# A change to a kernel

A Trainium2 kernel in raw Bass. Each change is traced through the code before it is run; then its result is given, and at the end why.

## The inputs

From the reference program:

~~~python
kernel_name = 'mk_decoder_postln_d1_seqx_r4_ec7d72'
~~~

The reference program's inputs, by name, type and shape:

~~~text
x: float32 [16, 256, 512]
ctx_2048: float32 [16, 256, 512]
L0_attn_Wq: float32 [512, 512]
L0_attn_bq: float32 [512]
L0_attn_Bq: float32 [16, 512]
L0_attn_Aq: float32 [512, 16]
L0_attn_Wk: float32 [512, 512]
L0_attn_bk: float32 [512]
L0_attn_Bk: float32 [16, 512]
L0_attn_Ak: float32 [512, 16]
L0_attn_Wv: float32 [512, 512]
L0_attn_bv: float32 [512]
L0_attn_Bv: float32 [16, 512]
L0_attn_Av: float32 [512, 16]
L0_attn_Wo: float32 [512, 512]
L0_attn_bo: float32 [512]
L0_attn_Bo: float32 [16, 512]
L0_attn_Ao: float32 [512, 16]
L0_xattn_Wq: float32 [256, 256]
L0_xattn_bq: float32 [256]
L0_xattn_Wk: float32 [256, 256]
L0_xattn_bk: float32 [256]
L0_xattn_Wv: float32 [256, 256]
L0_xattn_bv: float32 [256]
L0_xattn_Wo: float32 [256, 256]
L0_xattn_bo: float32 [256]
L0_ffn_w_gating: float32 [2, 512, 2048]
L0_ffn_w_linear: float32 [2048, 512]
~~~

## The kernel

This version passes the check below. Parts that the changes do not touch are left out, as marked.

~~~python
from contextlib import ExitStack
import concourse.bass as bass
from concourse import mybir
F32 = mybir.dt.float32
F32R = mybir.dt.float32r
BF16 = mybir.dt.bfloat16
FP8 = mybir.dt.float8e4
U16 = mybir.dt.uint16
U32 = mybir.dt.uint32
ALU = mybir.AluOpType
ACT = mybir.ActivationFunctionType
AX = mybir.AxisListType
P = 128
NB, L, D = 16, 256, 512
PAIRS = NB // 2
COLS = 2 * L
EPS = 1e-5
SH, SDH, RANK = 16, 32, 16
LORA_SCALE = 8.0 / RANK
S_SCALE = SDH ** -0.5
DC = D // P
SG = P // SDH
PROBS = 5
XH, XK = 16, 16
X_SCALE = XK ** -0.5
CC = L // P
XG = P // XK
TT = D // P
HID = 2048
HT = HID // P
QUARTERS = HID // D
# ... lines 32 to 38 left out
    def wait_ge(self, sem, n):
        if n > self.seen.get(id(sem), 0):
            self.engine.wait_ge(sem, n)
            self.seen[id(sem)] = n
# ... lines 43 to 45 left out
    def sb(self, name, shape, dt):
        return self.ctx.enter_context(self.nc.sbuf_tensor(f"{self.tag}_{name}", shape, dt))
    def ps(self, name, shape=(P, 512), dt=F32):
        return self.ctx.enter_context(self.nc.psum_tensor(f"{self.tag}_{name}", list(shape), dt))
    def sem(self, name):
        return self.ctx.enter_context(self.nc.semaphore(f"{self.tag}_{name}"))
def split3(pe, out, lhs, rhs, first, last):
    pe.matmul(out, lhs[0], rhs[0], start=first, stop=False)
    pe.matmul(out, lhs[1], rhs[0], start=False, stop=False)
    return pe.matmul(out, lhs[0], rhs[1], start=False, stop=last)
def self_attention_phase(nc, a, x1_dram, f, wg_dram, wo_dram):
    ctx = ExitStack()
    with ctx:
# ... lines 59 to 62 left out
        bqk = s.sb("bqk", [P, 2, DC], F32)
        bvb = s.sb("bvb", [P, D], F32)
# ... lines 65 to 67 left out
        mhalf = s.sb("mhalf", [P, 4], F32)
# ... lines 69 to 72 left out
        part = {n: s.sb(f"part_{n}", [P, COLS], F32R) for n in ["qh", "ql", "kh", "kl"]}
        qst = [s.sb(f"qst{n}", [P, SG, COLS], F32R) for n in range(3)]
        kst = [s.sb(f"kst{n}", [P, SG, COLS], F32R) for n in range(3)]
        v = [s.sb(f"v{n}", [P, 4, D], F32) for n in range(2)]
        prob = s.sb("prob", [P, PROBS, 2, L], F32)
        prob_2k = prob[:, 0:4, :, :].rearrange("p a t n -> p a (t n)")
        mneg = s.sb("mneg", [P, 2, 16], F32)
        mrow = s.sb("mrow", [16, 2, P], F32R)
        of = s.sb("of", [P, COLS], F32)
# ... lines 82 to 84 left out
        mv = s.sb("mv", [P, 4, 2], F32)
        rstd = s.sb("rstd", [P, 2, 4], F32)
# ... lines 87 to 89 left out
        pj = [s.ps(f"pj{n}") for n in range(3)]
        mb = [s.ps(f"mb{n}") for n in range(2)]
        eb = [s.ps(f"eb{n}") for n in range(2)]
        od = s.ps("od")
        U = PAIRS * SG
        S = 2 * SG
        MAX_AT, TURN_AT, EXP_AT = S + 2, 2 * S + 2, 2 * S + 5
# ... lines 97 to 110 left out
        slot_of = {job: slots[-1] for job, slots in chunk_slots.items()}
        at = {job: n for n, job in enumerate(chunk_slots)}
        chunks_in, ends_in = {}, {}
        for job, slots in chunk_slots.items():
# ... lines 115 to 119 left out
        m_at = {job: n for n, (_, _, job) in enumerate(sorted(m_order, key=lambda m: m[:2]))}
        SLOTS = range(S * (U + 5))
        s_cst, s_bias = s.sem("cst"), s.sem("bias")
        s_xraw, s_xnat = s.sem("xraw"), s.sem("xnat")
        s_xh, s_xl, s_xbo = s.sem("xh"), s.sem("xl"), s.sem("xbo")
        s_pj, s_pjfree = s.sem("pj"), s.sem("pjfree")
        s_hi = s.sem("hi")
        s_st = [s.sem(f"stack{n}") for n in range(3)]
        s_mb, s_mfree = s.sem("mb"), s.sem("mfree")
        s_row = [s.sem(f"row{n}") for n in range(2)]
        s_e, s_exp, s_av = s.sem("e"), s.sem("exp"), s.sem("av")
        s_rd, s_norm = s.sem("rd"), s.sem("norm")
        s_oh, s_ol = s.sem("oh"), s.sem("ol")
        s_bn, s_mv, s_ve, s_rstd, s_y = (s.sem(n) for n in ["bn", "mv", "ve", "rstd", "y"])
        s_out = s.sem("out")
# ... lines 135 to 138 left out
        f_tiles = [(f["wg"][k, c * P:(c + 1) * P, q * D:(q + 1) * D], wg_dram[q, :, k, c, :])
                   for q in range(QUARTERS) for k in range(2) for c in range(DC)]
# ... lines 141 to 144 left out
        def unit(slot, at_slot, steps=S):
            u, n = divmod(slot - at_slot, S)
            return (u, n) if 0 <= u < U and n < steps else None
# ... lines 148 to 157 left out
        def low_x(pool, wait, p):
            wait.wait_ge(s_xh, p + 1)
            pool.tensor_tensor(xl[:, :, :], xraw[:, :, :], xh[:, :, :].bitcast(F32),
                               ALU.subtract).then_inc(s_xl, 1)
# ... lines 162 to 309 left out
                def values(u, b):
                    wait.wait_ge(s_exp, S * u + SG * (b + 1))
                    wait.wait_ge(s_norm, 2 * u + b)
                    wait.wait_ge(s_pjfree, at["v", u // SG, 2 * b + 1] + 1)
                    for of_ones in (False, True):
                        for t in range(2):
                            for j in range(SG):
                                h = (u % SG) * SG + j
                                lhs = ones[:, :] if of_ones else \
                                    v[(u // SG) % 2][:, 2 * b + t, h * SDH:(h + 1) * SDH]
                                last = pe.matmul(od[32 * j:32 * j + 32, of_ones * L:(of_ones + 1) * L], lhs,
                                                 prob[:, (S * u + SG * b + j) % PROBS, t, :],
                                                 start=(t == 0), stop=(t == 1))
                    last.then_inc(s_av, 1)
# ... lines 324 to 439 left out
def merge_lora(nc, s, a, names, wh, wl, raw, lora_raw, lora, banks, load_xraw, high_x, low_x):
    s_zero, s_lora, s_w = s.sem("zero"), s.sem("lora"), [s.sem(f"wraw{n}") for n in range(4)]
    s_stack, s_rest = s.sem("lstack"), {"b": s.sem("lrestb"), "a": s.sem("lresta")}
    s_pr, s_sum, s_high = s.sem("lpr"), s.sem("lsum"), s.sem("lhigh")
    s_low = {"vector": s.sem("lowd"), "gpsimd": s.sem("lowp")}
    low_block = {"b": 1, "a": 2}
    BLOCK = 32
    TO_POOL = (2, 3)
    def remainder(engine, which, n):
        rows = slice(low_block[which] * BLOCK, low_block[which] * BLOCK + RANK)
        part = lora[which][rows, n, :]
# ... lines 451 to 457 left out
    with nc.Block() as block:
        @block.sync
        def _(sp):
# ... lines 461 to 473 left out
        def _(pe):
# ... lines 475 to 483 left out
        def _(dve):
# ... lines 485 to 498 left out
        def _(pool):
            pool.memset(lora_raw["a"][0:3 * BLOCK], 0.0).then_inc(s_zero, 1)
# ... lines 501 to 509 left out
        def _(act):
            act.wait_ge(s_lora, 16 * 6)
            for n in range(len(names)):
                for which in "ba":
                    act.activation(lora[which][0:3 * BLOCK, n, :], lora_raw[which][0:3 * BLOCK, n, :],
                                   ACT.Copy).then_inc(s_stack, 1)
            for n, name in enumerate(names):
                for c in range(DC):
                    act.wait_ge(s_sum, DC * n + c + 1)
# ... lines 519 to 531 stand in the diff
        names = ["q", "k", "v", "o"]
        groups = XH // XG
        wh = {n: s.sb(f"w{n}h", [P, CC, L], F32R) for n in names}
# ... lines 535 to 615 stand in the diff
            u, n = divmod(slot - at_slot, S)
            return (u, n) if 0 <= u < U and n < steps else None
        def output_half(slot, after):
            halves, left = divmod(slot - OUT_AT - after, S // 2)
            return divmod(halves, 2) if left == 0 and 0 <= halves < 2 * U else None
# ... lines 621 to 639 stand in the diff
            engine.tensor_tensor(xl[:, :, :], x1[b % 4][:, :, :], xh[:, :, :].bitcast(F32),
                                 ALU.subtract).then_inc(s_low, 1)
        def low_c(engine, wait, b):
            wait.wait_ge(s_hi, 2 * b + 2)
            engine.tensor_tensor(cl[:, :, :], craw[:, :, :], ch[:, :, :].bitcast(F32),
                                 ALU.subtract).then_inc(s_low, 1)
        with nc.Block() as block:
            @block.sync
            def _(sp):
                wait = Waits(sp)
# ... lines 650 to 666 stand in the diff
                    if slot == BATCH * 6:
                        wait.wait_ge(s_out[0], 32)
# ... lines 669 to 708 stand in the diff
            def _(pool):
                wait = Waits(pool)
                pool.memset(ident[:, :], 0.0).then_inc(s_id, 1)
                wait.wait_ge(s_id, 1)
# ... lines 713 to 763 stand in the diff
                for n in names:
                    wait.wait_ge(s_w[n], 16)
                    act.activation(wh[n][:, :, :], wraw[n][:, :, :], ACT.Copy).then_inc(s_wh, 1)
# ... lines 767 to 804 stand in the diff
                wait = Waits(pe)
                wait.wait_ge(s_cst, len(constants))
                wait.wait_ge(s_id, 2)
                def project_part(job, i):
# ... lines 809 to 817 left out
                    else:
                        b, t = job[1], job[2]
                        terms = [(slice(0, D), i, [w[name][:, i, t * P:(t + 1) * P] for w in (wh, wl)],
                                  [o[:, b % 2, i, :] for o in (oh, ol)])]
                    if name == "o":
# ... lines 823 to 835 stand in the diff
                    half, t = quad // 4, quad % 4
                    wait.wait_ge(s_exp, S * u + 4 * quad + 4)
                    wait.wait_ge(s_pjfree, at["v", u // 2, 1] + 1)
                    if t == 0:
                        wait.wait_ge(s_oc[1 - half], u + half)
                    for j in range(4):
                        last = pe.matmul(ob[32 * j:32 * j + 32, :],
                                         v[(u // 2) % 2][:, t, half, 4 * (u % 2) + j, :],
# ... lines 844 to 870 stand in the diff
                        wait.wait_ge(s_mfree, max(m - 2, m_at[u, S - 1] + 1))
                        pe.transpose(mb[m % 3][0:32, 0:P], mneg[:, u % 2, :], ident[:, :]).then_inc(s_mb, 1)
                    for job, i in parts_in.get(slot, []):
                        project_part(job, i)
            @block.vector
            def _(dve):
                wait = Waits(dve)
                for tile, value in constants:
                    dve.memset(tile, value).then_inc(s_cst, 1)
                for m, n in enumerate(names):
                    wait.wait_ge(s_wh, m + 1)
                    dve.tensor_tensor(wl[n][:, :, :], wraw[n][:, :, :], wh[n][:, :, :].bitcast(F32),
                                      ALU.subtract).then_inc(s_wl, 1)
# ... lines 884 to 956 stand in the diff
        s = Space(nc, ctx, "ff")
        wg = wg + [s.sb(f"wg{q}", [P, 2, DC, D], BF16) for q in range(len(wg), QUARTERS)]
        wo = s.sb("wo", [P, HT, D], BF16)
        ident = s.sb("ident", [P, P], F32)
        mhalf = s.sb("mhalf", [P, 4], F32)
        x2 = [x2_first] + [s.sb(f"x2_{n}", [P, 4, D], F32) for n in range(1, 3)]
# ... lines 963 to 971 left out
        mv = s.sb("mv", [P, 4, 2], F32)
        rstd = s.sb("rstd", [P, 2, 4], F32)
# ... lines 974 to 977 left out
        s_wo, s_cst = s.sem("wo"), s.sem("cst")
# ... lines 979 to 983 left out
        s_bn, s_mv, s_ve, s_rstd, s_y = (s.sem(n) for n in ["bn", "mv", "ve", "rstd", "y"])
        s_out = [s.sem(f"out{n}") for n in range(3)]
        turns = range(7, 7 + 2 * DC, 2)
        block = ctx.enter_context(nc.Block())
        def rows(dram, p):
            return dram.rearrange("(p t r) n -> p r t n", t=4, r=P)[p]
        @block.sync
        def _(sp):
# ... lines 992 to 1015 left out
        def _(pool):
# ... lines 1017 to 1041 left out
        def _(act):
# ... lines 1043 to 1067 left out
        def _(pe):
# ... lines 1069 to 1077 left out
            def down(p, t):
# ... lines 1079 to 1082 left out
                for h in range(HT):
                    last = pe.matmul(lb[n % 2][:, :], hq[p % 2][:, h, t * P:(t + 1) * P],
# ... lines 1085 to 1088 left out
            for p in range(PAIRS + 1):
                for h in range(HT):
                    n = HT * p + h
                    if p < PAIRS:
# ... lines 1093 to 1095 left out
                        for k, banks, done, free in [(0, gb, s_gb, s_gelu), (1, ub, s_ub, s_prod)]:
                            wait.wait_ge(free, n - 1)
                            for c in range(DC):
                                last = pe.matmul(banks[n % 2][:, :],
# ... lines 1100 to 1108 left out
        def _(dve):
# ... lines 1110 to 1135 left out
            for p in range(PAIRS + 1):
                for h in range(HT):
# ... lines 1138 to 1142 left out
                    if p and h % 4 == 3:
# ... lines 1144 to 1149 left out
                        dve.bn_stats(stats[:, t, :], x).then_inc(s_bn, 1)
                        wait.wait_ge(s_bn, m + 1)
                        dve.bn_aggr(mv[:, t, :], stats[:, t, :]).then_inc(s_mv, 1)
# ... lines 1153 to 1160 left out
    return nc.dram_tensor(name, array.shape, mybir.dt.from_np(array.dtype), kind="ExternalInput").ap()
def kernel(**inputs):
# ... lines 1163 to 1167 left out
    arrays = {}
    def give(name, array):
        return _dram(nc, arrays, name, np.ascontiguousarray(array))
    def rows_by_group(t, heads):
# ... lines 1172 to 1177 stand in the diff
    a = {"x": give("x", x_in.reshape(-1, D)),
         "xT": give("xT", x_in.reshape(PAIRS, COLS, D).transpose(0, 2, 1))}
    lora_a = []
    for n in "qkvo":
# ... lines 1182 to 1187 left out
        lora_a.append(low)
    a["lora_a"] = give("lora_a", np.stack(lora_a, 1))
    a["lora_b"] = give("lora_b", np.stack([inputs[sa + "B" + n] for n in "qkvo"], 1))
    x = {"c": give("c", inputs["ctx_2048"].reshape(-1, D))}
# ... lines 1192 to 1201 stand in the diff
        x["W" + n], x["b" + n] = give("xW" + n, w), give("xb" + n, b)
    out = nc.dram_tensor("out", (NB * L, D), F32, kind="ExternalOutput").ap()
    f = {"wg": give("wg", inputs["L0_ffn_w_gating"]), "wo": give("wo", inputs["L0_ffn_w_linear"])}
    build(nc, a, x, f, out)
    r = run_bass_kernel_spmd(nc, [arrays], core_ids=[0])
    return r.results[0]["out"].reshape(NB, L, D)
def build(nc, a, x, f, out):
    def scratch(name, shape, dt):
# ... lines 1210 to 1215 stand in the diff
    with ExitStack() as ctx:
        s = Space(nc, ctx, "next")
# ... lines 1218 to 1222 stand in the diff
~~~

## The check

Each version is built for the chip and then run in the instruction-level simulator with its race detector on. The run must end, and the outputs must be finite and agree with the reference within bounds. A version can fail by a data race, a semaphore race, a deadlock, NaN or inf, wrong values, a read of memory that it has not written, or a refusal by the build. The simulator fills memory that was never written with NaN and refuses most reads of bytes that still belong to an earlier tile.

## Change 1, to the kernel above

~~~diff
--- before.py
+++ after.py
@@ -519,13 +519,11 @@
                     act.activation(wh[name][:, c, :], raw[n][:, c, :], ACT.Copy).then_inc(s_high, 1)
                 if n == 0:
                     high_x(act, Waits(act), 0)
-Q_PARTS = [0, 0, 0, 1, 1, 2]
-K_PARTS = [0, 1, 2, 0, 1, 0]
-XROWS = XK * len(Q_PARTS)
+XROWS = 3 * XK
 XTILES = XG * TT
 XPROBS = 12
 SPREAD = D * 4 // P
-def cross_attention_phase(nc, a, x1_dram, x2_dram, wg_dram, wg, s_wg, x2_first, s_first):
+def cross_attention_phase(nc, a, x1_dram, x2_dram, inv_dram, wg_dram, wg, s_wg, x2_first, s_first):
     ctx = ExitStack()
     with ctx:
         s = Space(nc, ctx, "xa")
@@ -535,81 +533,84 @@
         wl = {n: s.sb(f"w{n}l", [P, CC, L], F32R) for n in names}
         bqk = s.sb("bqk", [P, 2, 2], F32)
         bo = s.sb("bo", [P, CC], F32)
-        bvb = s.sb("bvb", [P, 2 * L], F32)
+        bv = s.sb("bv", [P, CC], F32)
         ident = s.sb("ident", [P, P], F32)
         mhalf = s.sb("mhalf", [P, CC], F32)
         x1 = [s.sb(f"x1_{n}", [P, CC, D], F32) for n in range(4)]
         craw = s.sb("craw", [P, CC, D], F32)
         xh, xl, ch, cl = (s.sb(n, [P, CC, D], F32R) for n in ["xh", "xl", "ch", "cl"])
-        part = {n: s.sb(f"part_{n}", [P, 3, D], BF16) for n in "qk"}
-        rest = {n: s.sb(f"rest_{n}", [P, D], F32) for n in "qk"}
-        qst = [s.sb(f"qst{n}", [P, XG, D], BF16) for n in range(3)]
-        kst = [s.sb(f"kst{n}", [P, XG, D], BF16) for n in range(3)]
+        raw = {n: s.sb(f"raw_{n}", [P, D], F32) for n in "qk"}
+        part = {n: s.sb(f"part_{n}", [P, 2, D], F32R) for n in "qk"}
+        qst = [s.sb(f"qst{n}", [P, XG // 2, D], F32R) for n in range(3)]
+        kst = [s.sb(f"kst{n}", [P, XG // 2, D], F32R) for n in range(3)]
         v = [s.sb(f"v{n}", [P, TT, 2, XH // 2, 2 * XK], F32) for n in range(2)]
         prob = s.sb("prob", [P, XPROBS, D], F32)
         wraw = {n: prob[:, i, :].rearrange("p (b n) -> p b n", n=L) for i, n in enumerate(names)}
         mneg = s.sb("mneg", [P, 2, 32], F32)
-        mrow = s.sb("mrow", [32, 2, 2, P], BF16)
+        mrow = s.sb("mrow", [32, 2, P], F32R)
         oc = [s.sb(f"oc{n}", [P, D], F32) for n in range(2)]
         sums = s.sb("sums", [P, SPREAD], F32)
-        inv = s.sb("inv", [P, D], F32)
-        den = s.sb("den", [P, D], F32)
+        den = [s.sb(f"den{n}", [P, D], F32) for n in range(2)]
         of = s.sb("of", [P, D], F32)
         oh = s.sb("oh", [P, 2, groups, D], F32R)
         ol = s.sb("ol", [P, 2, groups, D], F32R)
         stats = s.sb("stats", [P, CC, 6], F32)
         mv = s.sb("mv", [P, CC, 2], F32)
-        rstd = s.sb("rstd", [P, 2, CC], F32)
-        pj = [s.ps(f"pj{n}") for n in range(2)]
+        rstd = s.sb("rstd", [P, 3, CC], F32)
+        pj = s.ps("pj")
         mb = [s.ps(f"mb{n}") for n in range(3)]
-        eb = [s.ps(f"eb{n}") for n in range(2)]
+        eb = [s.ps(f"eb{n}") for n in range(3)]
         ob = s.ps("ob")
         U = NB * 2
         S = XTILES
-        MAX_AT, TURN_AT, EXP_AT = S, 2 * S + 2, 2 * S + 10
+        STACK_AT = 20
+        MAX_AT, TURN_AT, EXP_AT = S + 8, 2 * S + 10, 2 * S + 18
         BATCH = 2 * S
         OUT_AT = EXP_AT + 19
         part_slots = {}
         for u in range(U):
-            part_slots["q", u] = [S * u + n for n in ((2, 6), (6, 10))[u % 2]]
-            part_slots["k", u] = [S * u + n for n in ((10, 13), (13, 14))[u % 2]]
+            part_slots["q", u] = [S * u + 2, S * u + 6]
+            part_slots["k", u] = [S * u + 10, S * u + 14]
         for b in range(NB):
-            for t, slots in enumerate([(15, 18), (22, 26)]):
-                part_slots["v", b, t] = [BATCH * b + n for n in slots]
-            for t, slots in enumerate([(-2, 1), (21, 25)]):
-                part_slots["o", b, t] = [BATCH * b + 5 * S + n for n in slots]
+            part_slots["v", b, 0] = [BATCH * b + 26, BATCH * b + 30]
+            part_slots["v", b, 1] = [BATCH * b + 50, BATCH * b + 54]
+            part_slots["o", b, 0] = [BATCH * (b + 2) + 58, BATCH * (b + 2) + 62]
+            part_slots["o", b, 1] = [BATCH * (b + 3) + 18, BATCH * (b + 3) + 22]
         for t in range(CC):
-            part_slots["o", NB - 1, t] = [BATCH * (NB - 1) + 5 * S + n for n in (-14 + t, 1 + t)]
+            part_slots["o", NB - 1, t] = [BATCH * (NB + 1) + n for n in ((26, 48), (50, 51))[t]]
         slot_of = {j: slots[-1] for j, slots in part_slots.items()}
         at = {j: n for n, j in enumerate(sorted(slot_of, key=lambda j: slot_of[j]))}
         parts_in, ends_in = {}, {}
-        for job in sorted(part_slots, key=lambda j: ("qkov".index(j[0]), *j[1:])):
+        for job in part_slots:
             ends_in.setdefault(slot_of[job], []).append(job)
             for i, slot in enumerate(part_slots[job]):
                 parts_in.setdefault(slot, []).append((job, i))
         m_order = [(S * u + MAX_AT + n, 0, (u, n)) for u in range(U) for n in range(S)]
         m_order += [(S * u + TURN_AT, 1, (u, "turn")) for u in range(U)]
         m_at = {job: n for n, (_, _, job) in enumerate(sorted(m_order, key=lambda m: m[:2]))}
-        SLOTS = range(S * (U + 5))
+        SLOTS = range(max(slot_of.values()) + 12)
         s_w = {n: s.sem("w" + n) for n in names}
         s_bias, s_wh, s_wl, s_cst, s_id = (s.sem(n) for n in ["bias", "wh", "wl", "cst", "id"])
+        s_bo, s_boe = s.sem("bo"), s.sem("boe")
         s_x1 = [s.sem(f"x1{n}") for n in range(4)]
         s_c = s.sem("c")
         s_hi, s_low = s.sem("xhi"), s.sem("xlow")
         s_pj, s_pjfree = s.sem("pj"), s.sem("pjfree")
-        s_p1, s_p2, s_p3 = s.sem("p1"), s.sem("p2"), s.sem("p3")
+        s_ph, s_pl = s.sem("ph"), s.sem("pl")
         s_st = [s.sem(f"stack{n}") for n in range(3)]
-        s_mb, s_mfree, s_mrow = s.sem("mb"), s.sem("mfree"), s.sem("mrow")
+        s_mb, s_mfree = s.sem("mb"), s.sem("mfree")
         s_row = [s.sem(f"row{n}") for n in range(2)]
         s_e, s_exp, s_av = s.sem("e"), s.sem("exp"), s.sem("av")
         s_oc = [s.sem("oc0"), s.sem("oc1")]
-        s_sums, s_inv, s_back, s_den = s.sem("sums"), s.sem("inv"), s.sem("back"), s.sem("den")
+        s_zero, s_sums, s_inv, s_back = s.sem("zero"), s.sem("sums"), s.sem("inv"), s.sem("back")
+        s_den = [s.sem("den0"), s.sem("den1")]
         s_o, s_of, s_oh, s_ol = s.sem("o"), s.sem("of"), s.sem("oh"), s.sem("ol")
-        s_bn, s_mv, s_ve, s_rstd, s_y = (s.sem(n) for n in ["bn", "mv", "ve", "rstd", "y"])
+        s_bn, s_mv, s_ve, s_rstd, s_nm, s_y = (s.sem(n) for n in ["bn", "mv", "ve", "rstd", "nm", "y"])
         s_out = [s.sem(f"out{n}") for n in range(4)]
-        constants = [(mhalf[:, :], -0.5), (inv[:, :], 0.0)]
+        constants = [(den[0][:, :], 0.0), (mhalf[:, :], -0.5)]
         constants += [(t[:, :, half, :, (1 - half) * XK:(2 - half) * XK], 1.0)
                       for t in v for half in range(2)]
+        one_rows = [k[side * 64 + 32:side * 64 + 64].bitcast(F32) for k in kst for side in range(2)]
         def rows(dram, b):
             return dram[b * L:(b + 1) * L, :].rearrange("(c r) n -> r c n", r=P)
         def unit(slot, at_slot, steps=S):
@@ -621,19 +622,22 @@
         def batch(slot, at_slot):
             b, left = divmod(slot - at_slot, BATCH)
             return b if left == 0 and 0 <= b < NB else None
-        def load_inputs(sp, wait, b):
+        def load_x(sp, wait, b):
             wait.wait_ge(s_out[b % 4], 32 * (b // 4))
             sp.dma_start(x1[b % 4][:, :, :], rows(x1_dram, b)).then_inc(s_x1[b % 4], 16)
+        def load_c(sp, wait, b):
             wait.wait_ge(s_hi, 2 * b)
             wait.wait_ge(s_low, 2 * b)
             sp.dma_start(craw[:, :, :], rows(a["c"], b)).then_inc(s_c, 16)
         def high_x(act, wait, b):
             wait.wait_ge(s_x1[b % 4], 16 * (b // 4 + 1))
             if b:
-                wait.wait_ge(s_pj, at["k", 2 * b - 1] + 1)
+                wait.wait_ge(s_pj, at["q", 2 * b - 1] + 1)
             act.activation(xh[:, :, :], x1[b % 4][:, :, :], ACT.Copy).then_inc(s_hi, 1)
         def high_c(act, wait, b):
             wait.wait_ge(s_c, 16 * (b + 1))
+            if b:
+                wait.wait_ge(s_pj, at["v", b - 1, 1] + 1)
             act.activation(ch[:, :, :], craw[:, :, :], ACT.Copy).then_inc(s_hi, 1)
         def low_x(engine, wait, b):
             wait.wait_ge(s_hi, 2 * b + 1)
@@ -650,17 +654,71 @@
                 def load_w(n):
                     sp.dma_start(wraw[n][:, :, :], a["W" + n].rearrange("(c r) n -> r c n", r=P))\
                       .then_inc(s_w[n], 16)
+                def stack(name, u):
+                    wait.wait_ge(s_pl, 2 * u + "qk".index(name) + 1)
+                    wait.wait_ge(s_e, S * (u - 2))
+                    dst, order = (qst, (0, 1, 0)) if name == "q" else (kst, (0, 0, 1))
+                    for r, m in enumerate(order):
+                        for side in range(2):
+                            row = side * 64 + r * XK
+                            sp.dma_start(dst[u % 3][row:row + XK].bitcast(F32),
+                                         part[name][side * 64:side * 64 + 64, m, :].bitcast(F32))\
+                              .then_inc(s_st[u % 3], 16)
                 load_w("q")
                 load_w("k")
-                load_inputs(sp, wait, 0)
+                load_x(sp, wait, 0)
+                load_c(sp, wait, 0)
                 load_w("v")
                 load_w("o")
                 sp.dma_start(bqk[:, 0, :], a["bq"]).then_inc(s_bias, 16)
                 sp.dma_start(bqk[:, 1, :], a["bk"]).then_inc(s_bias, 16)
                 sp.dma_start(bo[:, :], a["bo"]).then_inc(s_bias, 16)
-                for t in range(2):
-                    sp.dma_start(bvb[:, t * L:(t + 1) * L], a["bv"].partition_broadcast(P)).then_inc(s_bias, 16)
+                sp.dma_start(bv[:, :], a["bv"]).then_inc(s_bias, 16)
+                wait.wait_ge(s_cst, 1)
+                for half in range(2):
+                    sp.dma_start(inv_dram[half], den[0][0:8, :]).then_inc(s_zero, 16)
+                wait.wait_ge(s_zero, 32)
+                wait.wait_ge(s_id, 2 + len(one_rows))
                 for slot in SLOTS:
+                    if (un := unit(slot, TURN_AT + 1, 1)):
+                        u = un[0]
+                        wait.wait_ge(s_mfree, m_at[u, "turn"] + 1)
+                        for side in range(2):
+                            row = side * 64 + XROWS
+                            sp.dma_start(qst[u % 3][row:row + 1].bitcast(F32).rearrange("p j n -> p (j n)"),
+                                         mrow[side * 16:side * 16 + 16, u % 2, :].bitcast(F32))\
+                              .then_inc(s_row[u % 2], 16)
+                    if (un := output_half(slot, 1)):
+                        u, half = un
+                        wait.wait_ge(s_oc[half], u + 1)
+                        wait.wait_ge(s_back, 16 * (2 * u + half))
+                        sum_rows = oc[half][(1 - half) * XK::2 * XK, :].rearrange("j (s n) -> j s n", n=SPREAD)
+                        sp.dma_start(sums[:, :], sum_rows).then_inc(s_sums, 16)
+                    if (un := output_half(slot, 9)):
+                        u, half = un
+                        wait.wait_ge(s_inv, 2 * u + half + 1)
+                        wait.wait_ge(s_den[half], 16 * u)
+                        sp.dma_start(inv_dram[half][half::2, :].rearrange("j (s n) -> j s n", n=SPREAD),
+                                     sums[:, :]).then_inc(s_back, 16)
+                    if (un := output_half(slot, 14)):
+                        u, half = un
+                        wait.wait_ge(s_back, 16 * (2 * u + half + 1))
+                        wait.wait_ge(s_o, 2 * u + half - 1)
+                        spread = inv_dram[half].rearrange("j (o n) -> j o n", o=1).broadcast_to([8, XK, D])
+                        sp.dma_start(den[half][:, :], spread).then_inc(s_den[half], 16)
+                    if (un := unit(slot, STACK_AT, 1)):
+                        stack("q", un[0])
+                    if (un := unit(slot, STACK_AT + 5, 1)):
+                        stack("k", un[0])
+                    if (b := batch(slot, -40)):
+                        load_c(sp, wait, b)
+                    if (b := batch(slot, -27)):
+                        load_x(sp, wait, b)
+                    for job in ends_in.get(slot - 9, []):
+                        if job[0] == "o":
+                            _, b, t = job
+                            wait.wait_ge(s_y, CC * b + t + 1)
+                            sp.dma_start(rows(x2_dram, b)[:, t, :], x1[b % 4][:, t, :]).then_inc(s_out[b % 4], 16)
                     for q in range(2):
                         if slot == BATCH * (4 + q):
                             sp.dma_start(wg[q][:, :, :, :], wg_dram[q]).then_inc(s_wg[q], 16)
@@ -669,40 +727,6 @@
                         wait.wait_ge(s_out[1], 32)
                         sp.dma_start(x2_first[:, :, :], x2_dram.rearrange("(p t r) n -> p r t n", t=4, r=P)[0])\
                           .then_inc(s_first, 16)
-                    if (un := output_half(slot, 1)):
-                        u, half = un
-                        wait.wait_ge(s_oc[half], u + 1)
-                        wait.wait_ge(s_back, 16 * (2 * u + half))
-                        sum_rows = oc[half][(1 - half) * XK::2 * XK, :].rearrange("j (s n) -> j s n", n=SPREAD)
-                        sp.dma_start(sums[:, :], sum_rows).then_inc(s_sums, 16)
-                    if (un := output_half(slot, 5)):
-                        k = 2 * un[0] + un[1]
-                        wait.wait_ge(s_inv, k + 1)
-                        wait.wait_ge(s_den, k)
-                        sp.dma_start(inv[0::2 * XK, :].rearrange("j (s n) -> j s n", n=SPREAD), sums[:, :])\
-                          .then_inc(s_back, 16)
-                    if (un := unit(slot, TURN_AT + 1, 1)):
-                        u = un[0]
-                        wait.wait_ge(s_mfree, m_at[u, "turn"] + 1)
-                        for r in range(2):
-                            sp.dma_start(qst[u % 3][XROWS + r:XROWS + r + 1].rearrange("p j n -> p (j n)"),
-                                         mrow[:, u % 2, r, :]).then_inc(s_row[u % 2], 16)
-                    for job in ends_in.get(slot - 8, []):
-                        if job[0] in "qk":
-                            name, u = job
-                            wait.wait_ge(s_p3, 2 * u + "qk".index(name) + 1)
-                            wait.wait_ge(s_av, S // 4 * (u - 2))
-                            dst, order = (qst, Q_PARTS) if name == "q" else (kst, K_PARTS)
-                            for r, m in enumerate(order):
-                                sp.dma_start(dst[u % 3][r * XK:(r + 1) * XK], part[name][:, m, :])\
-                                  .then_inc(s_st[u % 3], 16)
-                    if (b := batch(slot, 3 - 2 * S)):
-                        load_inputs(sp, wait, b)
-                    for job in ends_in.get(slot - 7, []):
-                        if job[0] == "o":
-                            _, b, t = job
-                            wait.wait_ge(s_y, CC * b + t + 1)
-                            sp.dma_start(rows(x2_dram, b)[:, t, :], x1[b % 4][:, t, :]).then_inc(s_out[b % 4], 16)
                 for n in range(4):
                     sp.wait_ge(s_out[n], 32 * (NB // 4))
             @block.gpsimd
@@ -713,51 +737,59 @@
                 pool.affine_select(out=ident[:, :], in_=ident[:, :], compare_op=ALU.not_equal,
                                    fill=1.0, base=0, pattern=[[-1, P]], channel_multiplier=1)\
                     .then_inc(s_id, 1)
+                for n, block_of_ones in enumerate(one_rows):
+                    wait.wait_ge(s_id, n + 2)
+                    pool.memset(block_of_ones, 1.0).then_inc(s_id, 1)
+                wait.wait_ge(s_id, 2 + len(one_rows))
                 wait.wait_ge(s_cst, len(constants))
                 for slot in SLOTS:
-                    if 24 <= slot < 27:
-                        st = slot - 24
-                        wait.wait_ge(s_p3, 2)
-                        pool.memset(kst[st][XROWS:XROWS + 2], 1.0).then_inc(s_id, 1)
-                        wait.wait_ge(s_id, 3 + st)
-                    if (un := output_half(slot, 10)):
+                    for job in ends_in.get(slot - 2, []):
+                        if job[0] in "qk":
+                            name, u = job
+                            n = 2 * u + "qk".index(name)
+                            wait.wait_ge(s_pjfree, at[job] + 1)
+                            if u:
+                                wait.wait_ge(s_st[(u - 1) % 3], 192 * ((u - 1) // 3 + 1))
+                            pool.tensor_copy(part[name][:, 0, :], raw[name][:, :]).then_inc(s_ph, 1)
+                            wait.wait_ge(s_ph, n + 1)
+                            pool.tensor_tensor(part[name][:, 1, :], raw[name][:, :],
+                                               part[name][:, 0, :].bitcast(F32), ALU.subtract).then_inc(s_pl, 1)
+                    if (un := output_half(slot, 21)):
                         u, half = un
-                        wait.wait_ge(s_den, 2 * u + half + 1)
-                        pool.tensor_tensor(oc[half][:, :], oc[half][:, :], den[:, :], ALU.mult)\
+                        wait.wait_ge(s_den[half], 16 * (u + 1))
+                        pool.tensor_tensor(oc[half][:, :], oc[half][:, :], den[half][:, :], ALU.mult)\
                             .then_inc(s_o, 1)
-                    if (un := unit(slot, OUT_AT + 27, 1)):
+                    if (un := unit(slot, OUT_AT + 39, 1)):
                         u = un[0]
                         wait.wait_ge(s_o, 2 * u + 2)
                         wait.wait_ge(s_ol, u)
                         pool.tensor_tensor(of[:, :], oc[0][:, :], oc[1][:, :], ALU.add).then_inc(s_of, 1)
-                    if (un := unit(slot, OUT_AT + 30, 1)):
+                    if (un := unit(slot, OUT_AT + 43, 1)):
                         u = un[0]
                         wait.wait_ge(s_oh, u + 1)
                         pool.tensor_tensor(ol[:, u // 2 % 2, u % 2], of[:, :],
                                            oh[:, u // 2 % 2, u % 2].bitcast(F32), ALU.subtract)\
                             .then_inc(s_ol, 1)
+                    if (b := batch(slot, -17)):
+                        low_x(pool, wait, b)
+                    if (b := batch(slot, -8)):
+                        low_c(pool, wait, b)
                     for job in ends_in.get(slot - 3, []):
-                        if job[0] in "qk":
-                            name, u = job
-                            wait.wait_ge(s_pjfree, at[job] + 1)
-                            pool.tensor_copy(part[name][:, 1, :], rest[name][:, :]).then_inc(s_p2, 1)
-                            wait.wait_ge(s_p2, 2 * u + "qk".index(name) + 1)
-                            pool.tensor_tensor(part[name][:, 2, :], rest[name][:, :], part[name][:, 1, :],
-                                               ALU.subtract).then_inc(s_p3, 1)
-                    if (b := batch(slot, 21 - S)):
-                        low_x(pool, wait, b)
-                    if (b := batch(slot, 25 - S)):
-                        low_c(pool, wait, b)
-                    for job in ends_in.get(slot - 2, []):
                         if job[0] == "o":
                             _, b, t = job
                             n, one = CC * b + t, slice(t, t + 1)
                             wait.wait_ge(s_mv, n + 1)
                             pool.tensor_scalar(rstd[:, 0, one], mv[:, one, 1], EPS, None, ALU.add)\
                                 .then_inc(s_ve, 1)
-                            wait.wait_ge(s_ve, n + 1)
+                            wait.wait_ge(s_y, n - 1)
+                            pool.tensor_scalar(rstd[:, 2, one], mv[:, one, 0], -1.0, None, ALU.mult)\
+                                .then_inc(s_ve, 1)
+                            wait.wait_ge(s_ve, 2 * n + 2)
                             pool.tensor_tensor(rstd[:, 1, one], rstd[:, 0, one], mhalf[:, one], ALU.pow)\
                                 .then_inc(s_rstd, 1)
+                            wait.wait_ge(s_rstd, n + 1)
+                            pool.tensor_tensor(rstd[:, 2, one], rstd[:, 2, one], rstd[:, 1, one], ALU.mult)\
+                                .then_inc(s_nm, 1)
             @block.scalar
             def _(act):
                 wait = Waits(act)
@@ -767,38 +799,57 @@
                     if n == "k":
                         high_x(act, wait, 0)
                         high_c(act, wait, 0)
-                wait.wait_ge(s_bias, 16 * 5)
+                wait.wait_ge(s_bias, 16 * 4)
+                wait.wait_ge(s_cst, len(constants))
+                def columns(t):
+                    return t.rearrange("p (t f h d) -> p t f h d", t=2, f=2, d=XK)
                 for slot in SLOTS:
                     if (un := unit(slot, EXP_AT)):
                         u, n = un
                         e = S * u + n
                         wait.wait_ge(s_e, e + 1)
                         wait.wait_ge(s_av, (e - XPROBS) // 4 + 1)
-                        act.activation(prob[:, e % XPROBS, :], eb[e % 2][:, :], ACT.Exp, scale=X_SCALE)\
+                        act.activation(prob[:, e % XPROBS, :], eb[e % 3][:, :], ACT.Exp, scale=X_SCALE)\
                            .then_inc(s_exp, 1)
                     if (un := output_half(slot, 0)):
                         u, half = un
                         wait.wait_ge(s_av, S // 4 * u + 4 * half + 4)
                         wait.wait_ge(s_of, u)
                         act.activation(oc[half][:, :], ob[:, :], ACT.Copy).then_inc(s_oc[half], 1)
-                    if (un := unit(slot, OUT_AT + 29, 1)):
+                    for job in ends_in.get(slot - 1, []):
+                        n = at[job]
+                        if job[0] in "qk":
+                            name, u = job
+                            m, g = "qk".index(name), u % 2
+                            wait.wait_ge(s_pj, n + 1)
+                            wait.wait_ge(s_pl, 2 * u + m - 1)
+                            act.activation(raw[name][:, :], pj[:, :], ACT.Identity, bias=bqk[:, m, g:g + 1])\
+                               .then_inc(s_pjfree, 1)
+                        elif job[0] == "v":
+                            _, b, t = job
+                            wait.wait_ge(s_av, S // 4 * 2 * (b - 1))
+                            wait.wait_ge(s_pj, n + 1)
+                            for half in range(2):
+                                last = act.activation(
+                                    v[b % 2][:, 2 * t:2 * t + 2, half, :, half * XK:(half + 1) * XK],
+                                    columns(pj[:, :])[:, :, half], ACT.Copy)
+                            last.then_inc(s_pjfree, 1)
+                    if (un := unit(slot, OUT_AT + 41, 1)):
                         u = un[0]
                         wait.wait_ge(s_of, u + 1)
                         if u >= 4:
                             wait.wait_ge(s_pj, at["o", u // 2 - 2, CC - 1] + 1)
                         act.activation(oh[:, u // 2 % 2, u % 2], of[:, :], ACT.Copy).then_inc(s_oh, 1)
-                    for job in ends_in.get(slot - 1, []):
-                        if job[0] in "qk":
-                            name, u = job
-                            m, g, n = "qk".index(name), u % 2, at[job]
-                            wait.wait_ge(s_pj, n + 1)
-                            if u:
-                                wait.wait_ge(s_st[(u - 1) % 3], 192 * ((u - 1) // 3 + 1))
-                            act.activation(part[name][:, 0, :], pj[n % 2][:, :], ACT.Identity,
-                                           bias=bqk[:, m, g:g + 1]).then_inc(s_p1, 1)
-                    if (b := batch(slot, 20 - S)):
+                    for job in ends_in.get(slot - 6, []):
+                        if job[0] == "o":
+                            _, b, t = job
+                            one, x = slice(t, t + 1), x1[b % 4][:, t, :]
+                            wait.wait_ge(s_nm, CC * b + t + 1)
+                            act.activation(x, x, ACT.Identity, bias=rstd[:, 2, one], scale=rstd[:, 1, one])\
+                               .then_inc(s_y, 1)
+                    if (b := batch(slot, -18)):
                         high_x(act, wait, b)
-                    if (b := batch(slot, 24 - S)):
+                    if (b := batch(slot, -9)):
                         high_c(act, wait, b)
             @block.tensor
             def _(pe):
@@ -823,13 +874,13 @@
                         wait.wait_ge(s_oh, groups * b + i + 1)
                         wait.wait_ge(s_ol, groups * b + i + 1)
                     else:
-                        wait.wait_ge(s_hi, 2 * b + 2)
-                        wait.wait_ge(s_low, 2 * b + 2)
+                        wait.wait_ge(s_hi, 2 * b + (1 if name == "q" else 2))
+                        wait.wait_ge(s_low, 2 * b + (1 if name == "q" else 2))
                     if i == 0:
                         wait.wait_ge(s_wl, names.index(name) + 1)
-                        wait.wait_ge(s_pjfree, n - 1)
+                        wait.wait_ge(s_pjfree, n)
                     for cols, c, lhs, rhs in terms:
-                        last = split3(pe, pj[n % 2][:, cols], lhs, rhs, c == 0, c == CC - 1)
+                        last = split3(pe, pj[:, cols], lhs, rhs, c == 0, c == CC - 1)
                     if i == 1:
                         last.then_inc(s_pj, 1)
                 def values(u, quad):
@@ -844,27 +895,36 @@
                                          prob[:, (S * u + 4 * quad + j) % XPROBS, :],
                                          start=(t == 0), stop=(t == TT - 1))
                     last.then_inc(s_av, 1)
+                wait.wait_ge(s_w["o"], 16)
+                wait.wait_ge(s_bias, 16 * 4)
+                for t in range(CC):
+                    for c in range(CC):
+                        last = pe.matmul(ob[:, t:t + 1], wraw["o"][:, c, t * P:(t + 1) * P], bv[:, c:c + 1],
+                                         start=(c == 0), stop=(c == CC - 1))
+                last.then_inc(s_bo, 1)
                 for slot in SLOTS:
+                    if (un := unit(slot, EXP_AT)):
+                        u, n = un
+                        e, t = S * u + n, n // 4 % 4
+                        head = 4 * (n // 16) + n % 4
+                        rows_of = slice(head % 2 * 64, head % 2 * 64 + XROWS + 1)
+                        wait.wait_ge(s_wl, 4)
+                        wait.wait_ge(s_row[u % 2], 32 * (u // 2 + 1))
+                        wait.wait_ge(s_exp, e - 2)
+                        pe.matmul(eb[e % 3][:, :], kst[u % 3][rows_of, head // 2, t * P:(t + 1) * P],
+                                  qst[u % 3][rows_of, head // 2, :], start=True, stop=True).then_inc(s_e, 1)
+                    if (un := unit(slot, MAX_AT)):
+                        u, n = un
+                        m, t = m_at[un], n // 2 % TT
+                        rows_of = slice((n + 1) % 2 * 64, (n + 1) % 2 * 64 + XROWS)
+                        wait.wait_ge(s_st[u % 3], 192 * (u // 3 + 1))
+                        wait.wait_ge(s_mfree, m - 2)
+                        pe.matmul(mb[m % 3][:, :], qst[u % 3][rows_of, n // 8, t * P:(t + 1) * P],
+                                  kst[u % 3][rows_of, n // 8, :], start=True, stop=True).then_inc(s_mb, 1)
                     if (un := unit(slot, EXP_AT + 34, 1)):
                         values(un[0], 7)
-                    if (un := unit(slot, EXP_AT)):
-                        u, n = un
-                        e, j, t = S * u + n, 4 * (n // 16) + n % 4, n // 4 % 4
-                        wait.wait_ge(s_wl, 4)
-                        wait.wait_ge(s_row[u % 2], 32 * (u // 2 + 1))
-                        wait.wait_ge(s_id, 5)
-                        wait.wait_ge(s_exp, e - 1)
-                        pe.matmul(eb[e % 2][:, :], kst[u % 3][0:XROWS + 2, j, t * P:(t + 1) * P],
-                                  qst[u % 3][0:XROWS + 2, j, :], start=True, stop=True).then_inc(s_e, 1)
                     if (un := unit(slot, EXP_AT + 6, S - 7)) and un[1] % 4 == 0:
                         values(un[0], un[1] // 4)
-                    if (un := unit(slot, MAX_AT)):
-                        u, n = un
-                        m, t = m_at[un], n % TT
-                        wait.wait_ge(s_st[u % 3], 192 * (u // 3 + 1))
-                        wait.wait_ge(s_mfree, m - 2)
-                        pe.matmul(mb[m % 3][:, :], qst[u % 3][0:XROWS, n // TT, t * P:(t + 1) * P],
-                                  kst[u % 3][0:XROWS, n // TT, :], start=True, stop=True).then_inc(s_mb, 1)
                     if (un := unit(slot, TURN_AT, 1)):
                         u = un[0]
                         m = m_at[u, "turn"]
@@ -884,73 +944,41 @@
                     if n == "k":
                         low_x(dve, wait, 0)
                         low_c(dve, wait, 0)
-                wait.wait_ge(s_bias, 16 * 5)
-                wait.wait_ge(s_cst, len(constants))
-                def columns(t):
-                    return t.rearrange("p (t f h d) -> p t f h d", t=2, f=2, d=XK)
+                wait.wait_ge(s_bias, 16 * 4)
+                wait.wait_ge(s_bo, 1)
+                dve.tensor_tensor(bo[:, :], ob[:, 0:CC], bo[:, :], ALU.add).then_inc(s_boe, 1)
+                wait.wait_ge(s_boe, 1)
                 for slot in SLOTS:
                     if (un := unit(slot, MAX_AT)):
                         u, n = un
                         m = m_at[un]
                         wait.wait_ge(s_mb, m + 1)
-                        dve.tensor_reduce(mneg[:, u % 2, n:n + 1], mb[m % 3][:, :], AX.X, ALU.max,
+                        column = (n + 1) % 2 * 16 + n // 8 * 4 + n // 2 % TT
+                        dve.tensor_reduce(mneg[:, u % 2, column:column + 1], mb[m % 3][:, :], AX.X, ALU.max,
                                           negate=True).then_inc(s_mfree, 1)
-                    if (un := output_half(slot, 4)):
-                        k = 2 * un[0] + un[1]
-                        wait.wait_ge(s_sums, 16 * (k + 1))
-                        dve.reciprocal(sums[:, :], sums[:, :]).then_inc(s_inv, 1)
-                    if (un := output_half(slot, 9)):
-                        half, k = un[1], 2 * un[0] + un[1]
-                        wait.wait_ge(s_back, 16 * (k + 1))
-                        wait.wait_ge(s_o, k)
-                        dve.stream_shuffle(den[:, :], inv[:, :], [half] * XK + [1 - half] * XK)\
-                           .then_inc(s_den, 1)
                     if (un := unit(slot, TURN_AT, 1)):
                         u = un[0]
                         m = m_at[u, "turn"]
                         wait.wait_ge(s_mb, m + 1)
                         wait.wait_ge(s_row[u % 2], 32 * (u // 2))
-                        dve.tensor_copy(mrow[:, u % 2, 0, :], mb[m % 3][0:32, 0:P]).then_inc(s_mrow, 1)
-                        wait.wait_ge(s_mrow, u + 1)
-                        dve.tensor_tensor(mrow[:, u % 2, 1, :], mb[m % 3][0:32, 0:P], mrow[:, u % 2, 0, :],
-                                          ALU.subtract).then_inc(s_mfree, 1)
+                        dve.tensor_copy(mrow[:, u % 2, :], mb[m % 3][0:32, 0:P]).then_inc(s_mfree, 1)
                     for job in ends_in.get(slot - 1, []):
-                        n = at[job]
-                        if job[0] in "qk":
-                            name, u = job
-                            j, m, g = 2 * u + "qk".index(name), "qk".index(name), u % 2
-                            wait.wait_ge(s_p1, j + 1)
-                            wait.wait_ge(s_p3, j - 1)
-                            dve.scalar_tensor_tensor(rest[name][:, :], pj[n % 2][:, :], bqk[:, m, g:g + 1],
-                                                     part[name][:, 0, :], ALU.add, ALU.subtract)\
-                               .then_inc(s_pjfree, 1)
-                        elif job[0] == "o":
+                        if job[0] == "o":
+                            n = at[job]
                             _, b, t = job
                             x = x1[b % 4]
                             wait.wait_ge(s_pj, n + 1)
-                            dve.scalar_tensor_tensor(x[:, t, :], pj[n % 2][:, :], bo[:, t:t + 1],
+                            dve.scalar_tensor_tensor(x[:, t, :], pj[:, :], bo[:, t:t + 1],
                                                      x[:, t, :], ALU.add, ALU.add).then_inc(s_pjfree, 1)
                             wait.wait_ge(s_pjfree, n + 1)
                             dve.bn_stats(stats[:, t, :], x[:, t, :]).then_inc(s_bn, 1)
                             wait.wait_ge(s_bn, CC * b + t + 1)
+                            wait.wait_ge(s_nm, CC * b + t - 1)
                             dve.bn_aggr(mv[:, t, :], stats[:, t, :]).then_inc(s_mv, 1)
-                        else:
-                            _, b, t = job
-                            wait.wait_ge(s_av, S // 4 * 2 * (b - 1))
-                            wait.wait_ge(s_pj, n + 1)
-                            for half in range(2):
-                                last = dve.tensor_tensor(
-                                    v[b % 2][:, 2 * t:2 * t + 2, half, :, half * XK:(half + 1) * XK],
-                                    columns(pj[n % 2][:, :])[:, :, half], columns(bvb[:, :])[:, :, half],
-                                    ALU.add)
-                            last.then_inc(s_pjfree, 1)
-                    for job in ends_in.get(slot - 6, []):
-                        if job[0] == "o":
-                            _, b, t = job
-                            one, x = slice(t, t + 1), x1[b % 4][:, t, :]
-                            wait.wait_ge(s_rstd, CC * b + t + 1)
-                            dve.tensor_scalar(x, x, mv[:, one, 0], rstd[:, 1, one], ALU.subtract, ALU.mult)\
-                               .then_inc(s_y, 1)
+                    if (un := output_half(slot, 8)):
+                        k = 2 * un[0] + un[1]
+                        wait.wait_ge(s_sums, 16 * (k + 1))
+                        dve.reciprocal(sums[:, :], sums[:, :]).then_inc(s_inv, 1)
 def ffn_phase(nc, wg_dram, wo_dram, x2_dram, wg, s_wg, x2_first, s_first, out):
     ctx = ExitStack()
     with ctx:
@@ -1172,6 +1200,9 @@
         g = P // (t.shape[-1] // heads)
         v = t.reshape(*t.shape[:-1], heads // g, g, -1)
         return np.swapaxes(v, -1, -2).reshape(t.shape)
+    def rows_by_side(t):
+        v = t.reshape(-1, XH // XG, XG // 2, 2, XK)
+        return v.transpose(0, 1, 3, 4, 2).reshape(t.shape)
     def by_partition(t):
         return t.reshape(-1, P).T
     sa, xa = "L0_attn_", "L0_xattn_"
@@ -1192,10 +1223,10 @@
     for n in "qkvo":
         w, b = inputs[xa + "W" + n].T, inputs[xa + "b" + n]
         if n in "qk":
-            w, b = rows_by_group(w, XH), by_partition(rows_by_group(b, XH))
+            w, b = rows_by_side(w), by_partition(rows_by_side(b))
         if n == "v":
-            w, b = (np.swapaxes(t.reshape(-1, XH // XG, 2, XG // 2, XK), 1, 2).reshape(t.shape)
-                    for t in (w, b))
+            w = np.swapaxes(w.reshape(-1, XH // XG, 2, XG // 2, XK), 1, 2).reshape(w.shape)
+            b = by_partition(np.swapaxes(b.reshape(XH // XG, 2, XG // 2, XK), 1, 2))
         if n == "o":
             w = np.swapaxes(w.reshape(XH // XG, 2, XG // 2, XK, L), 1, 2).reshape(w.shape)
             b = by_partition(b)
@@ -1210,6 +1241,7 @@
         return nc.dram_tensor(name, shape, dt, kind="Internal").ap()
     x1 = scratch("x1", (NB * L, D), F32)
     x2 = scratch("x2", (NB * L, D), F32)
+    inv = scratch("inv", (2, 8, D), F32)
     wg_rounded = scratch("wg_rounded", (QUARTERS, P, 2, DC, D), BF16)
     wo_rounded = scratch("wo_rounded", (P, HT, D), BF16)
     self_attention_phase(nc, a, x1, f, wg_rounded, wo_rounded)
@@ -1218,5 +1250,5 @@
         wg = [s.sb(f"wg{q}", [P, 2, DC, D], BF16) for q in range(2)]
         s_wg = [s.sem(f"wg{q}") for q in range(QUARTERS)]
         x2_first, s_first = s.sb("x2_first", [P, 4, D], F32), s.sem("x2_first")
-        cross_attention_phase(nc, x, x1, x2, wg_rounded, wg, s_wg, x2_first, s_first)
+        cross_attention_phase(nc, x, x1, x2, inv, wg_rounded, wg, s_wg, x2_first, s_first)
         ffn_phase(nc, wg_rounded, wo_rounded, x2, wg, s_wg, x2_first, s_first, out)
~~~

### Trace

1. Hunks in order.
 - Header: `XROWS = 3 * XK` = 48; `inv_dram` becomes an argument.
 - Allocations: `bv` replaces `bvb`; `raw`, `part`, `qst`, `kst` and `mrow` become F32/F32R; `den` is doubled and `inv` leaves SBUF. PSUM is now one `pj`, three `mb`, three `eb`, one `ob`.
 - Slots, jobs and semaphores are renumbered; `one_rows` is new.
 - SP: stacking, row sums, reciprocals through DRAM, split loads.
 - Pool: hi/lo split, `rstd`. Act: `raw`, `v`, final normalise. PE: `ob` used for a bias product, 49-row matmuls. DVE: fewer jobs.
 - Host: `rows_by_side`, permuted `bv`; `build` adds DRAM `inv`.

2. Space. PSUM: 1+3+3+1 = 8 banks, the full set. SBUF in KiB: `wh`+`wl` 16, `x1` 16, `craw` 4, `xh..cl` 16, `raw` 4, `part` 8, `qst`+`kst` 48, `v` 16, `prob` 24, `oc` 4, `den` 4, `of` 2, `oh`+`ol` 16: 178. `ident`, `mneg`, `mrow` add 1.75; the outer `wg` and `x2_first` add 24. That is 203.75 KiB = 208640 bytes. Smalls: `bqk` 16, `bo` 8, `bv` 8, `mhalf` 8, `sums` 64, `stats` 48, `mv` 16, `rstd` 24 = 192. Total 208832 of about 212992 usable. Against the old version the growth is 16 bytes.

3. Can two jobs interleave in the single `pj`? S = 32, BATCH = 64. Modulo 64: q 2,6 and 34,38; k 10,14 and 42,46; v 26,30 and 50,54; o(t=1) 18,22; o(t=0) 58,62. They are disjoint. For b = 15 the o slots are 1114,1136 and 1138,1139, while o(14,1) ends at 1110. No overlap, and `wait.wait_ge(s_pjfree, n)` holds each job until the previous one was evacuated. Act and DVE both increment `s_pjfree`, but that same chain makes the increments strictly sequential.

4. Is the `ob` bias product safe? It computes `wraw["o"]`^T `bv` into columns 0 and 1. The second group's start clears the bank's bits, not its data, as the Trainium skill's PSUM page states; column 0 is complete by then. DVE reads after `s_bo`. The first `values` overwrites `ob` at slot 88: does PE wait for DVE's read? MAX with m = 3 (slot 43) needs `s_mfree` 1, which DVE gives only after `wait.wait_ge(s_boe, 1)`. Ordered. `wraw["o"]` lies in `prob[:, 3]`; Exp writes there after an `s_e` from PE, whose matmuls complete in program order, after `s_wl` 4.

5. Bias algebra. `bv` becomes (group, j, half, d), the very swap applied to the rows of `o`. Normalised probabilities sum to one, so adding Wo·bv to `bo` is exact in meaning.

6. Layout of q and k. `rows_by_side` gives partition side*64 + d*4 + j; a stack copy of 64 partitions fills 16 rows × 4 j, matching. Head is 2j + side; EXP uses `head % 2`, `head // 2`. Orders (0,1,0) against (0,0,1) give hh + lh + hl. MAX writes column side*16 + 4j + t, with n = 8j + 2t + s, a bijection over 32. A turn's 16 rows × 128 fill 4 × 512 of row 48 or 112.

7. Who writes the ones row? `one_rows` covers 32–63 and 96–127 of all three `kst`; `s_id` reaches 2+6 = 8. SP waits for 8 before any stack copy, which then replaces 32–47 and 96–111. PE follows through `s_st`, so row 48 is initialised. `qst` row 48 comes under `s_row`. Row bases 0 and 64 with 48 or 49 rows are legal row tiles.

8. Could two row tiles hit one bank together, which the skill's PSUM page warns is a collision? EXP alternates sides, but `eb[e % 3]` is reused only after `s_exp` ≥ e-2, meaning e-3 was read. MAX has `s_mfree` ≥ m-2. Concurrent pairs use distinct banks.

9. Reuse of stacks. `stack` waits `s_e` ≥ 32(u-2): unit u-3's last EXP is slot 32u+17, the stack is at 32u+20 and 32u+25. MAX of u-3 is earlier on PE. Twelve copies give 192, as waited. `part` is rewritten at 32u+8 after `s_st[(u-1) % 3]`, issued by 32u-7. `raw` rewrite waits `s_pl` ≥ 2u+m-1, the previous use of that name.

10. Inputs. load_c at 64b-40 needs low_c(b-1), slot 64b-72. load_x at 64b-27 needs outputs of b-4, issued at 64(b-1)+31 = 64b-33. high_x at 64b-18 waits q(2b-1), ended 64b-26; high_c at 64b-9 waits v(b-1,1), ended 64b-10. The body of the q/k terms is left out; the new waits imply that q reads x alone and k, v read c. The low parts' buffers inherit the order through `s_hi`.

11. Reciprocals. Zeros go to `inv_dram` from `den[0]`, memset first (`s_cst` 1), and `s_zero` 32 is waited. Half 0 writes rows 0,2,4,6, spread to partitions 32j..32j+15, where the values are; half 1 takes odd rows. The other rows stay zero and cancel the ones columns. Store waits `s_den[half]` 16u, load waits `s_back` for its own store and `s_o` ≥ 2u+half-1, the previous multiply. `sums` reload waits `s_back`. DRAM read-after-write is covered by completion counts.

12. Slot order for deadlock: oc +0, sums +1, reciprocal +8, store +9, load +14, multiply +21, `of` +39, `oh` +41, `ol` +43. For u = 31 `ol` is slot 1136, the slot of o(15,0)'s second part; Pool there needs Act slot 1134 and Pool 1132 only. No cycle.

13. v on Act: at 64b+31 it waits `s_av` 16(b-1), whose last quad ran at 64b+20. The strided copy from PSUM and the ones constants (`s_cst` 6) are fine. The first of its two copies carries no increment; Act is FIFO and the halves are disjoint.

14. Normalise: Pool writes -mean, waits `s_ve` 2n+2, pow, waits `s_rstd`, multiplies, `s_nm`. Rewrites wait `s_y` n-1; `bn_aggr` waits `s_nm` n-1. Act computes x·rstd − mean·rstd. Last store is slot 1148 inside `range(1151)`.

15. Weighing: no fault found. The riskiest new access is the early use of `ob`, closed by `s_boe` through `s_mfree`; the next is the DRAM bounce, closed by `s_back` and `s_den`. The residual doubt is a builder rule on an F32R operand or on the new DRAM broadcast. The forecast is a pass.

Verdict before the run: it passes the check (chance of passing: 80 in 100).

### Result

The version deadlocked.

~~~text
DeadlockException: Deadlock detected!
simulate(): machine quiescent with 36 timeline(s) still parked — deadlock:
  core 0 I-10418: parked on SemWait { wait: SyncWait { sync_type: semaphore, id: 196, ant_name: Some("xa_of"), wait_mode: sem_ge_imm, wait_value: Some(1), wait_reg: None }, receive_overhead_ns: 8 }
  core 0 I-13535: parked on SemWait { wait: SyncWait { sync_type: semaphore, id: 187, ant_name: Some("xa_oc0"), wait_mode: sem_ge_imm, wait_value: Some(2), wait_reg: None }, receive_overhead_ns: 29 }
[cut]
~~~

## Trying a fix

The message, cut after two of 36 parked timelines, shows a wait for `xa_of` 1 and one for `xa_oc0` 2. `EXP_AT` is 82 and `OUT_AT` 101. At slot 133 Act copies unit 1's half 0 and waits for `s_of` 1. Pool gives that at slot 140 (`OUT_AT + 39`). Before it, at slot 136, Pool splits q of unit 4 and waits for its `s_pjfree`, which Act gives at 135, behind its parked copy. The `xa_oc0` wait, likely PE's quad 4 of unit 1, waits for that copy. The change set this off by moving `of` from +27 to +39. A repair must place `of` before +32, and half 1's multiply no later. Multiply +15 (half 1: +31) and `of` +31 do so without another `oc` buffer.

~~~diff
--- before.py
+++ after.py
@@ -755,10 +755,10 @@
                             pool.tensor_tensor(part[name][:, 1, :], raw[name][:, :],
                                                part[name][:, 0, :].bitcast(F32), ALU.subtract).then_inc(s_pl, 1)
-                    if (un := output_half(slot, 21)):
+                    if (un := output_half(slot, 15)):
                         u, half = un
                         wait.wait_ge(s_den[half], 16 * (u + 1))
                         pool.tensor_tensor(oc[half][:, :], oc[half][:, :], den[half][:, :], ALU.mult)\
                             .then_inc(s_o, 1)
-                    if (un := unit(slot, OUT_AT + 39, 1)):
+                    if (un := unit(slot, OUT_AT + 31, 1)):
                         u = un[0]
                         wait.wait_ge(s_o, 2 * u + 2)
~~~

Pool now gives `s_of` u at the slot before Act's next half 0 copy. The multiply still follows the load at +14, and precedes `of` in code within slot +31. `s_ol` u comes from +11, so `of` is not rewritten early. Every wait recounted in the slots then points to an earlier slot, or to work of the same slot without a return path. No space or count changes. The remaining risk is a later race or wrong value that the deadlock hid. Chance of passing: 83 in 100.

The patched version passed the check.

The run confirms that the patched version passes; it was not run on a chip. The patch cures the fault by reordering Pool's queue. It gives up slack: the multiply now comes one slot after the load instead of seven, and the reciprocal, store and load could move earlier to restore some. "A repair must place `of` before +32" is too strong: by the slots, Pool's q split could instead move behind `of`, which was not run. The two changed lines were not tested apart. By the slots neither would do alone: `of` at +31 would wait for a multiply that Pool issues later, and with `of` at +39 the q split still comes first.

## Why change 1 failed

The deciding rule comes from the code: each stream runs its waits in program order, so a producer queued behind a wait for its own consumer's later work never arrives. In the passing kernel the sum stood at `OUT_AT + 27`, five slots before the next unit's copy. A chip would hang too; the Trainium skill's page on debugging hangs lists unsatisfiable semaphore waits as a cause.

The trace in hindsight. Step 12 went wrong. It listed "oc +0" and "`of` +39", then closed with "No cycle" after testing only u = 31, which has no next unit. It assumed that offsets rising within one unit settle the order, and never tested the wait that crosses units, `wait.wait_ge(s_of, u)`.

Units repeat every 32 slots, so +39 lies at +7 of the next unit. Setting u = 1 and listing Pool's work in those seven slots would have shown the cycle before the run.

Step 15 therefore ranked the wrong risks: it named the early use of `ob` and the DRAM bounce. The trace named no fault at all. The patched version passes with both of those accesses unchanged in kind.

To carry over. When a producer's slot offset grows in a software-pipelined kernel, compare it, less the period, with the slot of each next-unit wait on its semaphore. If it does not fall earlier, look for work ahead of it on the producer's queue that needs, directly or through another engine, something that the waiting engine issues after that wait.
